# A change to a kernel

A Trainium2 kernel in raw Bass. Each change is traced through the code before it is run; then its result is given, and at the end why.

## The inputs

From the reference program:

~~~python
kernel_name = 'mk_cond_seq_d2_seqx_r2_79ede9'
~~~

The reference program's inputs, by name, type and shape:

~~~text
x: float32 [64, 128, 512]
cond_2048: float32 [64, 1024]
mask_BxSx1_fk1: float32 [64, 128, 1]
mask_BxS_ff1: float32 [64, 128]
L0_cond_ln_w: float32 [512]
L0_cond_ln_b: float32 [512]
L0_cond_Wq: float32 [512, 512]
L0_cond_bq: float32 [512]
L0_cond_Wk: float32 [512, 512]
L0_cond_bk: float32 [512]
L0_cond_Wv: float32 [512, 512]
L0_cond_bv: float32 [512]
L0_cond_W_emb: float32 [1024, 1024]
L0_cond_b_emb: float32 [1024]
L0_cond_ln2_w: float32 [512]
L0_cond_ln2_b: float32 [512]
L0_cond_W_out: float32 [512, 512]
L0_cond_b_out: float32 [512]
L1_cond_norm_w: float32 [512]
L1_cond_norm_b: float32 [512]
L1_cond_q_w: float32 [512, 512]
L1_cond_q_b: float32 [512]
L1_cond_k_w: float32 [512, 512]
L1_cond_k_b: float32 [512]
L1_cond_v_w: float32 [512, 512]
L1_cond_v_b: float32 [512]
L1_cond_emb_w: float32 [1024, 1024]
L1_cond_emb_b: float32 [1024]
L1_cond_sb_norm_w: float32 [512]
L1_cond_sb_norm_b: float32 [512]
L1_cond_out_w: float32 [512, 512]
L1_cond_out_b: float32 [512]
~~~

## The kernel

This version passes the check below. Parts that the changes do not touch are left out, as marked.

~~~python
from contextlib import ExitStack
from itertools import islice, zip_longest
import concourse.bass as bass
from concourse import mybir
F32 = mybir.dt.float32
F32R = mybir.dt.float32r
ALU = mybir.AluOpType
ACT = mybir.ActivationFunctionType
AX_X = mybir.AxisListType.X
P = 128
PAIR = 2
# ... lines 12 to 17 stand in the diff
    return pair * per + k
def f32(ap):
    return ap.bitcast(F32)
# ... lines 21 to 25 left out
def build(nc, T, out):
    x_d, cond_d = T["x"], T["cond_2048"]
    B, S, D = x_d.shape
    TE = cond_d.shape[1]
    NP = B // PAIR
    C = D // P
# ... lines 32 to 37 left out
    mask_d = nc.dram_tensor("mask_parts", [2, 2, B, S], F32).ap()
    root = ExitStack()
    with root:
        def sem(name):
            return root.enter_context(nc.semaphore(name))
        def sb(name, shape, dt=F32):
            return root.enter_context(nc.sbuf_tensor(name, shape, dt))
        ps = [root.enter_context(nc.psum_tensor(f"bank{i}", [P, 512], F32)) for i in range(8)]
        m = Tiles()
        m.w_hi = sb("w_hi", [P, 4, C, D], F32R)
        m.w_lo = sb("w_lo", [P, 4, C, D], F32R)
        m.ident = sb("ident", [P, P])
# ... lines 50 to 52 left out
        m.vec = sb("vec", [P, 64])
        m.mask_col = sb("mask_col", [P, 2, B])
        m.mask_off = sb("mask_off", [P, B])
# ... lines 56 to 58 left out
        m.eps = sb("eps", [P, 2])
        m.neg_half = sb("neg_half", [P, 2])
        m.chunk_of = sb("chunk_of", [P, 32])
        m.seen = sb("seen", [P, 1])
# ... lines 63 to 65 left out
        m.xT_hi = sb("xT_hi", [P, C, PAIR, P], F32R)
        m.xT_lo = sb("xT_lo", [P, C, PAIR, P], F32R)
# ... lines 68 to 81 left out
        m.x1 = halves(m.ends, "p (b d) -> p b d", b=PAIR)[1]
        m.v_bias_flat = sb("v_bias", [P, PAIR * D])
        m.v_bias = m.v_bias_flat[:].rearrange("p (b d) -> p b d", b=PAIR)
# ... lines 85 to 93 stand in the diff
        m.allocate = sb
# ... lines 95 to 101 stand in the diff
            vec_rows[name] = (at, n)
            at += n
        def vcol(name, c):
            r = vec_rows[name][0] + c
# ... lines 106 to 112 stand in the diff
        s1 = {n: sem("l1_" + n) for n in (
            "stats", "var", "var_eps", "rstd", "xn", "xT_ps", "xT_hi", "xT_lo", "masks", "v_bias",
            "x_biased", "qk_ps", "k", "q", "masks_in", "v_ps", "v", "s_ps", "top", "prob", "pT_ps", "pT",
            "yT_ps", "yT", "y_ps", "p_sum", "y", "y_stats", "y_var", "y_var_eps", "y_rstd", "z", "z_ps",
            "gains", "g", "tanh", "silu", "h_hi", "h_lo", "o_ps", "out", "g_last", "stored0", "stored1", "raw0", "raw1", "raw2", "raw3",
            "rows_in", "part_ps", "part", "scaled", "sum_ps", "bias", "hi", "lo_qk", "lo_vo")}
        e = [{n: sem(f"l{l}_emb_{n}") for n in ("in0", "in1", "in2", "in3", "ps", "rows", "T_ps", "scale",
                                                 "done")} for l in range(2)]
        emb_w = (T["L0_cond_W_emb"], T["L1_cond_emb_w"])
# ... lines 122 to 128 left out
        opening = first_steps(nc, m, s0, ps, T, sem, emb[0], x_d, x_in[0], mask_d, vec_rows, vcol, B, D, C, KE)
        second = layer1(nc, m, s0, s1, ps, T, emb[1], x1_d, out, x_in[1], mask_d, vec_rows, vcol, B, NP, D, C, HC,
                        H1, D1)
        layer0(nc, root, m, s0, s1, ps, T, emb[0], opening, second, x_d, x1_d, x_in[0], mask_d, B, NP, D, C, H0, D0)
def first_steps(nc, m, s, ps, T, sem, emb, x_d, x_in, mask_d, vec_rows, vcol, B, D, C, KE):
    Q, K, V, O = range(4)
    BQ, BV, BO = range(3)
# ... lines 136 to 143 stand in the diff
    mask_hi = h_flat[:, 0:2 * P].rearrange("b (l t) -> b l t", l=2)
    mask_lo = h_flat[:, 2 * P:4 * P].rearrange("b (l t) -> b l t", l=2)
    cond = m.v1[0:B, :]
    cond_tanh = m.z_flat[0:B, :]
# ... lines 148 to 155 stand in the diff
    X_BANKS = (6, 7)
# ... lines 157 to 181 stand in the diff
        for dst, src in loads:
            sp.dma_start(dst, src).then_inc(small_in, 16)
        load_rows(sp, x_d, m.xr, 0, 0, x_in)
        for n in WEIGHTS:
            sp.dma_start(raw[n], T["L0_cond_" + names[n]].rearrange("(c p) n -> p c n", p=P)).then_inc(raw_in[n], 16)
            if n == K:
                sp.dma_start(cond, T["cond_2048"]).then_inc(cond_in, 16)
        for k, name in ((BQ, "L0_cond_bq"), (BV, "L0_cond_bv"), (BO, "L0_cond_b_out")):
# ... lines 190 to 202 stand in the diff
        pool.wait_ge(made, ZEROED)
        nc.gpsimd.affine_select(out=m.ident[:], in_=m.ident[:], compare_op=ALU.not_equal, fill=1.0, base=0,
# ... lines 205 to 216 stand in the diff
        nc.gpsimd.memset(att[0:64, :, :, P:P + 1], 1.0)
        nc.gpsimd.memset(att[64:128, :, :, P + 1:P + 2], 1.0).then_inc(s["preset"], 1)
        pool.wait_ge(s["preset"], 2)
        pool.wait_ge(s["var"], 1)
        nc.gpsimd.tensor_tensor(m.ve[:], m.mv[:, :, 1], m.eps[:], ALU.add).then_inc(s["var_eps"], 1)
        pool.wait_ge(s["var_eps"], 1)
        nc.gpsimd.tensor_tensor(m.rstd[:], m.ve[:], m.neg_half[:], ALU.pow).then_inc(s["rstd"], 1)
# ... lines 224 to 229 stand in the diff
        for c in range(C):
            nc.gpsimd.tensor_tensor(m.w_lo[:, O, c, :], raw[O][:, c, :], f32(m.w_hi[:, O, c, :]),
                                    ALU.subtract).then_inc(s["out_lo"], 1)
        pool.wait_ge(s["out_lo"], C)
        yield
    def scalar(act):
        def high(n):
            act.wait_ge(raw_in[n], 16)
            if n == O:
                nc.scalar.activation(m.w_hi[:, n], raw[n], ACT.Copy).then_inc(s["split_hi"], C)
            else:
                for c in range(C):
                    nc.scalar.activation(m.w_hi[:, n, c, :], raw[n][:, c, :], ACT.Copy,
                                         scale=vcol("L0_cond_ln_w", c)).then_inc(s["split_hi"], 1)
        def part(k):
            act.wait_ge(part_ps, k + 1)
            if k == 2:
# ... lines 247 to 265 stand in the diff
            act.wait_ge(s["xT_ps"], b + 1)
            nc.scalar.activation(m.xT_hi[:, :, b, :], ps[X_BANKS[b]][:, :].rearrange("p (c t) -> p c t", c=C),
                                 ACT.Copy).then_inc(s["xT_hi"], 1)
        part(0)
# ... lines 270 to 272 left out
        part(1)
        high(V)
        high(O)
        part(2)
        act.wait_ge(cond_ps, 1)
# ... lines 278 to 284 stand in the diff
        def low(n, chunks):
            for c in chunks:
                dve.wait_ge(s["split_hi"], WEIGHTS.index(n) * C + c + 1)
                last = nc.vector.scalar_tensor_tensor(m.w_lo[:, n, c, :], raw[n][:, c, :], vcol("L0_cond_ln_w", c),
                                                      f32(m.w_hi[:, n, c, :]), ALU.mult, ALU.subtract)
# ... lines 290 to 292 left out
        dve.wait_ge(mask_ps, 1)
        nc.vector.tensor_scalar(mask_in, mask_in, -1.0, 1.0, ALU.mult, ALU.add).then_inc(mask_step, 1)
        dve.wait_ge(mask_step, 1)
        nc.vector.tensor_scalar(mask_in, mask_in, BIG, None, ALU.mult).then_inc(mask_step, 1)
        dve.wait_ge(mask_step, 2)
        nc.vector.reduce_max(mask_top, mask_in, AX_X).then_inc(mask_step, 1)
        dve.wait_ge(mask_step, 3)
        for n in range(2):
            last = nc.vector.tensor_scalar(mask_in[:, n, :], mask_in[:, n, :], mask_top[:, n:n + 1], None, ALU.subtract)
        last.then_inc(mask_step, 1)
        dve.wait_ge(mask_step, 4)
        nc.vector.tensor_copy(mask_hi, mask_in).then_inc(mask_step, 1)
        dve.wait_ge(mask_step, 5)
        nc.vector.tensor_tensor(mask_lo, mask_in, f32(mask_hi), ALU.subtract).then_inc(mask_step, 1)
        dve.wait_ge(x_in, 16)
        for b in range(PAIR):
# ... lines 309 to 315 stand in the diff
        for b in range(PAIR):
            last = nc.vector.bn_aggr(m.mv[:, b], m.stats[:, b])
        last.then_inc(s["var"], 1)
        dve.wait_ge(vec_ready, 1)
        dve.wait_ge(s["rstd"], 1)
        for b in range(PAIR):
            nc.vector.tensor_scalar(m.xn[:, b], m.xr[:, 0, b], m.mv[:, b, 0:1], m.rstd[:, b:b + 1], ALU.subtract,
                                    ALU.mult).then_inc(s["xn"], 1)
        low(K, range(C))
        for b in range(PAIR):
# ... lines 326 to 339 stand in the diff
        yield
        for k, n in ((1, BQ), (2, BV)):
            dve.wait_ge(small_in3, 48)
            dve.wait_ge(sum_ps, k + 1)
            nc.vector.tensor_tensor(m.bias_all[:, n, :], ps[SUM_BANKS[k]][:, :], m.bias_all[:, n, :],
                                    ALU.add).then_inc((s["q_bias"], s["bias_v"])[k - 1], 1)
# ... lines 346 to 348 left out
    def tensor(pe):
        def part(k):
            n = PARTS[k]
            pe.wait_ge(raw_in[n], 16)
            for c in range(C):
                last = nc.tensor.matmul(ps[PART_BANKS[k]][32 * c:32 * c + 32, :],
                                        vcol("L0_cond_ln_b", c).broadcast_to([P, 32]), raw[n][:, c, :], start=True,
                                        stop=True, tile_position=(0, 32 * c))
# ... lines 357 to 367 stand in the diff
        pe.wait_ge(mask_step, 4)
        nc.tensor.transpose(ps[2][:, 0:B], mask_in[:, 1, :], m.ident[0:B, 0:B]).then_inc(mask_ps, 1)
        for b in range(PAIR):
            pe.wait_ge(s["xn"], b + 1)
            for c in range(C):
                last = nc.tensor.transpose(ps[X_BANKS[b]][:, c * P:(c + 1) * P], m.xn[:, b, c * P:(c + 1) * P],
                                           m.ident[:])
            last.then_inc(s["xT_ps"], 1)
        pe.wait_ge(vec_ready, 2)
# ... lines 377 to 383 stand in the diff
        part(1)
        yield
        total(1)
        part(2)
        pe.wait_ge(cond_step, 1)
        pe.wait_ge(s["xT_lo"], PAIR)
        for k in range(KE):
# ... lines 391 to 397 stand in the diff
        pe.wait_ge(s["q_bias"], 1)
        total(2)
        yield
        pe.wait_ge(s["bias_v"], 1)
        pe.wait_ge(cond_ready, 1)
# ... lines 403 to 408 stand in the diff
        self.nc, self.s, self.w, self.cond_T = nc, s, w, cond_T
        self.half_gain, self.half_shift, self.ident = half_gain, half_shift, ident
        self.bias, self.norm_gain, self.norm_shift = columns
        self.B, self.D, self.C, self.KE = B, D, C, KE
        self.wide = 2 * D // self.PARTS
    def room(self, parts, spare):
        B, C, D = self.B, self.C, self.D
        self.parts = [r.rearrange("p (k f) -> p k f", k=self.KE) for r in parts]
        self.rows = spare[:, 0:D]
# ... lines 418 to 423 left out
    def products(self, pe, bank):
        last = None
        for q in range(0, self.PARTS, 2):
            for t in range(2):
                pe.wait_ge(self.s[f"in{q + t}"], 16)
            at = q // 2 * self.wide
# ... lines 430 to 436 left out
    def copy_rows(self, dve, bank):
        dve.wait_ge(self.s["ps"], 1)
        self.nc.vector.tensor_copy(self.rows, bank[:, :]).then_inc(self.s["rows"], 1)
    def turned(self, pe, bank):
        pe.wait_ge(self.s["rows"], 1)
# ... lines 442 to 444 left out
    def leave_bank(self, dve, bank):
        nc, B, C = self.nc, self.B, self.C
        dve.wait_ge(self.s["T_ps"], 1)
        for c in range(C):
            at = (c % 2) * P + (c // 2) * B
# ... lines 450 to 453 left out
    def gains(self, dve):
        nc, C = self.nc, self.C
# ... lines 456 to 463 left out
        nc.vector.tensor_scalar(self.half_shift, self.shift, 0.5, None, ALU.mult).then_inc(self.s["done"], 1)
# ... lines 465 to 469 left out
def project_features(nc, w_hi, w_lo, m, f, a_hi, a_lo, dst, C, first, last=True):
    fs = slice(f * P, (f + 1) * P)
    for c in range(C):
        yield nc.tensor.matmul(dst, w_hi[:, m, c, fs], a_hi[:, c], start=(first and c == 0), stop=False)
        yield nc.tensor.matmul(dst, w_hi[:, m, c, fs], a_lo[:, c], start=False, stop=False)
        yield nc.tensor.matmul(dst, w_lo[:, m, c, fs], a_hi[:, c], start=False, stop=(last and c == C - 1))
def turn_halves(nc, ident, banks, blocks):
    half = P // 2
    for n, src in enumerate(blocks):
        for r in range(2):
            rows = slice(half * r, half * r + half)
# ... lines 481 to 483 left out
def run(steps):
    last = None
    for last in steps:
        pass
    return last
# ... lines 489 to 494 left out
def bodies(eng, NP, body, before=None):
# ... lines 496 to 506 left out
def layer0(nc, ctx, m, s, s1, ps, T, emb, opening, second, x_d, x1_d, x_in, mask_d, B, NP, D, C, H, DH):
    Q, K, V, O = range(4)
    BQ, BV, BO = range(3)
    HB = 2
    DV = DH + 1
    DY = P + HB
    HALF = P // 2
    A_BANKS, O_BANKS, Y_BANKS = (6, 2), (4, 0), ((5, 1), (6, 7))
    X_BANKS, KEY_BANKS, QUERY_BANKS = (2, 3), (6, 7), (0, 1)
    w_hi, w_lo, ident, bias_all, mask_col, xr = m.w_hi, m.w_lo, m.ident, m.bias_all, m.mask_col, m.xr
    half_gain, half_shift, eps, neg_half, seen = m.half_gain, m.half_shift, m.eps, m.neg_half, m.seen
    xn, xT_hi, xT_lo, stats, mv, ve, rstd = m.xn, m.xT_hi, m.xT_lo, m.stats, m.mv, m.ve, m.rstd
    z, g, th, hs, h_hi, h_lo, x1, v_bias, mask_now = m.z, m.g, m.th, m.hs, m.h_hi, m.h_lo, m.x1, m.v_bias, m.mask_now
    def sb(name, shape):
        return ctx.enter_context(nc.sbuf_tensor(name, shape, F32))
    n = PAIR * D
    k_exp = m.heads[:, 0:n].rearrange("p (c b t) -> p c b t", c=C, b=PAIR)
    q_exp = m.heads[:, n:2 * n].rearrange("p (b d) -> p b d", b=PAIR)
    qT = m.heads[:, 2 * n:3 * n].rearrange("p (b c t) -> p b c t", b=PAIR, c=C)
    k_rows = m.heads[:, 3 * n:4 * n].rearrange("p (b c t) -> p b c t", b=PAIR, c=C)
# ... lines 527 to 534 stand in the diff
    q_sum = sb("q_sum", [P, PAIR, H])
    stats_y = sb("stats_y", [P, PAIR, 6])
    mv_y = sb("mv_y", [P, PAIR, 2])
# ... lines 538 to 541 left out
    LAST_O_BANKS = (5, 7)
    block = ctx.enter_context(nc.Block())
    @block.sync
# ... lines 545 to 555 stand in the diff
                sp.dma_start(x1_d[prev * PAIR + b], x1[:, b]).then_inc(stored, 16)
        def body(i, first, more, last):
            if not first:
                store(i - 1)
# ... lines 560 to 568 stand in the diff
                sp.wait_ge(emb.s["ps"], 1)
                for n, name in enumerate(("q_w", "k_w", "v_w", "out_w")):
                    sp.dma_start(m.raw[n], T["L1_cond_" + name].rearrange("(c p) n -> p c n", p=P))\
                        .then_inc(s1[f"raw{n}"], 16)
                for n, name in ((3, "v_b"), (4, "out_b")):
                    sp.dma_start(bias_all[:, n, :], T["L1_cond_" + name].rearrange("(o d) -> o d", o=1)
                                 .broadcast_to([P, D])).then_inc(s1["rows_in"], 16)
# ... lines 576 to 581 left out
    def _(pool):
        start = opening["gpsimd"](pool)
        next(start)
        following = second["gpsimd"](pool)
        def inverse_root(n, var, e, to, var_eps_sem, rstd_sem, pair):
            nc.gpsimd.tensor_tensor(e[:], var[:, :, 1], eps[:], ALU.add).then_inc(var_eps_sem, 1)
            pool.wait_ge(var_eps_sem, seq(1, pair, 1))
            nc.gpsimd.tensor_tensor(to[:], e[:], neg_half[:], ALU.pow).then_inc(rstd_sem, 1)
        def end(prev):
            pool.wait_ge(s["y_var"], seq(1, prev, 1))
            inverse_root(0, mv_y, ve_y, rstd_y, s["y_var_eps"], s["y_rstd"], prev)
# ... lines 593 to 598 stand in the diff
        def low_parts(prev):
            for b in range(PAIR):
                pool.wait_ge(s["h_hi"], seq(PAIR, prev, b + 1))
                nc.gpsimd.tensor_tensor(h_lo[:, :, b, :], hs[:, b], f32(h_hi[:, :, b, :]),
                                        ALU.subtract).then_inc(s["h_lo"], 1)
        def residual(pair, slot):
# ... lines 605 to 608 left out
        def value_bias(pair, first):
# ... lines 610 to 613 left out
            nc.gpsimd.tensor_copy(mask_now[:], mask_col[:, 0, bass.ds(pair * PAIR, PAIR)]).then_inc(s["masks"], 1)
            pool.wait_ge(s["masks"], seq(1, pair, 1))
            for b in range(PAIR):
                last = nc.gpsimd.tensor_tensor(v_bias[:, b], bias_all[:, BV, :],
                                               mask_now[:, b:b + 1].broadcast_to([P, D]), ALU.mult)
            last.then_inc(s["v_bias"], 1)
# ... lines 620 to 625 stand in the diff
                next(following)
            if first:
                residual(0, 0)
# ... lines 629 to 631 left out
            if not last:
                residual(i + 1, (i + 1) % RING)
# ... lines 634 to 644 left out
    def _(dve):
# ... lines 646 to 648 left out
        following = second["vector"](dve)
        def row_stats(pair, slot):
            dve.wait_ge(x_in, seq(16, pair, 16))
            for b in range(PAIR):
                nc.vector.bn_stats(stats[:, b], xr[:, slot, b]).then_inc(s["stats"], 1)
# ... lines 654 to 663 left out
        def x_low(pair):
            for r in range(2):
                rows = slice(HALF * r, HALF * r + HALF)
                dve.wait_ge(s["xT_hi"], seq(2, pair, r + 1))
                nc.vector.tensor_tensor(xT_lo[:, :, :, rows],
                                        ps[X_BANKS[r]][:, :].rearrange("p (c b t) -> p c b t", c=C, b=PAIR),
                                        f32(xT_hi[:, :, :, rows]), ALU.subtract).then_inc(s["xT_lo"], 1)
# ... lines 671 to 675 left out
        def end_silus(prev):
            for b in range(PAIR):
                dve.wait_ge(s["tanh"], seq(PAIR, prev, b + 1))
                nc.vector.scalar_tensor_tensor(hs[:, b], th[:, b], 1.0, g[:, b], ALU.add,
                                               ALU.mult).then_inc(s["silu"], 1)
        def end_add(prev, slot, b, bank):
            if isinstance(prev, int) and prev > 0 and b == 0:
                dve.wait_ge(stored, seq(16 * PAIR, prev - 1, 16 * PAIR))
            dve.wait_ge(s["o_ps"], seq(PAIR, prev, b + 1))
            dve.wait_ge(s["x_biased"], seq(1, prev, 1))
# ... lines 686 to 695 stand in the diff
            nc.vector.tensor_tensor(q_exp[:, b], ps[2 + b][:, :], bias_all[:, BQ, :], ALU.add).then_inc(s["q"], 1)
            dve.wait_ge(s["q"], seq(PAIR, i, b + 1))
            nc.vector.reduce_max(q_max[:, b], q3, AX_X).then_inc(s["q_max"], 1)
            dve.wait_ge(s["q_max"], seq(PAIR, i, b + 1))
            nc.vector.tensor_tensor(q3, q3, q_max[:, b].unsqueeze(2).broadcast_to([P, H, DH]),
                                    ALU.subtract).then_inc(s["q_less"], 1)
        def values(i, b):
            dve.wait_ge(s["v_bias"], seq(1, i, 1))
            dve.wait_ge(s["v_ps"], seq(PAIR, i, b + 1))
            nc.vector.scalar_tensor_tensor(v[:, b, :, 0:DH], ps[4 + b][:, :].rearrange("p (h d) -> p h d", h=H),
                                           mask_now[:, b:b + 1], v_bias[:, b].rearrange("p (h d) -> p h d", h=H),
                                           ALU.mult, ALU.add).then_inc(s["v"], 1)
# ... lines 708 to 713 left out
        def weights_of(i):
            for b in range(PAIR):
# ... lines 716 to 719 left out
                for r in range(2):
                    rows = slice(DH * r, DH * r + DH)
# ... lines 722 to 803 left out
    def _(act):
        def x_high(pair):
            act.wait_ge(s["xT_ps"], seq(PAIR, pair, PAIR))
            for r in range(2):
                nc.scalar.activation(xT_hi[:, :, :, HALF * r:HALF * r + HALF],
                                     ps[X_BANKS[r]][:, :].rearrange("p (c b t) -> p c b t", c=C, b=PAIR),
                                     ACT.Copy).then_inc(s["xT_hi"], 1)
        def key_exps(i):
            for j in range(2):
# ... lines 813 to 820 stand in the diff
            act.wait_ge(s["q_less"], seq(PAIR, i, b + 1))
            nc.scalar.activation(q_exp[:, b], q_exp[:, b], ACT.Exp).then_inc(s["q_exp"], 1)
        def gates(prev, some):
            act.wait_ge(s["gains"], seq(1, prev, 1))
            for b in some:
# ... lines 826 to 834 left out
        def h_high(prev):
            for b in range(PAIR):
                act.wait_ge(s["silu"], seq(PAIR, prev, b + 1))
                nc.scalar.activation(h_hi[:, :, b, :], hs[:, b], ACT.Copy).then_inc(s["h_hi"], 1)
        def query_T(i):
            act.wait_ge(s["q_tr"], seq(1, i, 1))
            for r in range(2):
                nc.scalar.activation(qT[:, :, :, HALF * r:HALF * r + HALF],
                                     ps[QUERY_BANKS[r]][:, :].rearrange("p (b c t) -> p b c t", b=PAIR, c=C),
                                     ACT.Copy).then_inc(s["qT"], 1)
        emit(opening["scalar"](act))
        following = second["scalar"](act)
# ... lines 847 to 875 left out
    def _(pe):
# ... lines 877 to 879 left out
        following = second["tensor"](pe)
# ... lines 881 to 890 left out
        def out_rows(prev, b, bank):
            pe.wait_ge(s["h_lo"], seq(PAIR, prev, b + 1))
            done = None
            for done in project_rows(nc, w_hi, w_lo, O, h_hi, h_lo, b, ps[bank], C):
                yield
            done.then_inc(s["o_ps"], 1)
        def keys_turned():
            banks = [ps[n] for n in KEY_BANKS]
            turn_halves(nc, ident, banks, [k_exp[:, c, b, :] for b in range(PAIR) for c in range(C)])\
                .then_inc(s["k_tr"], 1)
        def queries_turned():
            banks = [ps[n] for n in QUERY_BANKS]
            turn_halves(nc, ident, banks, [q_exp[:, b, c * P:(c + 1) * P] for b in range(PAIR) for c in range(C)])\
                .then_inc(s["q_tr"], 1)
# ... lines 905 to 915 stand in the diff
            if first:
                keys(0)
# ... lines 918 to 927 stand in the diff
                if f == 0:
                    pe.wait_ge(emb.s["scale"], 1)
# ... lines 930 to 938 stand in the diff
                next(following)
            for b in range(PAIR):
                if b == 1 and first:
                    next(start)
                if b == 1 and not first:
                    z_transposed(i - 1)
                run(project_rows(nc, w_hi, w_lo, Q, xT_hi, xT_lo, b, ps[2 + b], C)).then_inc(s["q_ps"], 1)
            if first:
                next(start)
            run(project_rows(nc, w_hi, w_lo, V, xT_hi, xT_lo, 0, ps[4], C)).then_inc(s["v_ps"], 1)
            value_steps = project_rows(nc, w_hi, w_lo, V, xT_hi, xT_lo, 1, ps[5], C)
            run(islice(value_steps, 3 * C - 1))
            pe.wait_ge(s["k_exp"], seq(2, i, 2))
            pe.wait_ge(s["q_exp"], seq(PAIR, i, PAIR))
# ... lines 953 to 956 left out
            run(value_steps).then_inc(s["v_ps"], 1)
# ... lines 958 to 969 left out
            for b in range(PAIR):
                if b == 1 and not last:
                    pe.wait_ge(s["xT_lo"], seq(2, i + 1, 2))
                elif b == 1:
                    pe.wait_ge(s1["xT_lo"], PAIR)
                for c in range(C):
                    for r in range(2):
                        rows = slice(DH * r, DH * r + DH)
                        done = nc.tensor.matmul(ps[A_BANKS[b]][rows, c * DV:(c + 1) * DV], k_rows[:, b, c, rows],
                                                v[:, b, 2 * c + r, :], start=True, stop=True,
                                                tile_position=(0, DH * r))
                done.then_inc(s["att_ps"], 1)
# ... lines 982 to 986 left out
            for b in range(PAIR):
                banks = Y_BANKS[b]
                pe.wait_ge(s["att"], seq(PAIR, i, b + 1))
                for c in range(C):
                    done = nc.tensor.matmul(ps[banks[c // 2]][:, (c % 2) * DY:(c % 2 + 1) * DY], qT[:, b, c, :],
                                            att[:, b, c, :], start=True, stop=True)
                done.then_inc(s["y_ps"], 1)
# ... lines 994 to 1005 left out
def layer1(nc, m, s0, s, ps, T, emb, x1_d, out, x_in, mask_d, vec_rows, vcol, B, NP, D, C, HC, H, DH):
    Q, K, V, O = range(4)
    BV, BO = 3, 4
    w_hi, w_lo, ident, bias_all, mask_col, xr = m.w_hi, m.w_lo, m.ident, m.bias_all, m.mask_col, m.xr
    half_gain, half_shift, eps, neg_half, seen, qk_bias = \
        m.half_gain, m.half_shift, m.eps, m.neg_half, m.seen, m.qk_bias
    xn, xT_hi, xT_lo, stats, mv, ve, rstd = m.xn, m.xT_hi, m.xT_lo, m.stats, m.mv, m.ve, m.rstd
    z, g, th, hs, h_hi, h_lo, y_out, v_bias, mask_now = m.z, m.g, m.th, m.hs, m.h_hi, m.h_lo, m.x1, m.v_bias, m.mask_now
    one_rows, chunk_of, top, mask_rows = m.one_rows, m.chunk_of, m.top, m.mask_rows1
    def sb(name, shape):
        return m.allocate(name, shape)
# ... lines 1017 to 1042 left out
        if isinstance(pair, int) and pair in (0, LAST):
            return LAST_V_BANKS if pair else FIRST_V_BANKS
        return V_BANKS
    def sync(sp):
        def load_masks(pair):
            for a in range(HC):
                sp.dma_start(f32(mask_rows[DH * a:DH * a + 2, :]),
                             mask_d[1, :, bass.ds(pair * PAIR, PAIR)].rearrange("r b t -> r (b t)"))\
                    .then_inc(s["masks_in"], 16)
# ... lines 1052 to 1054 left out
        def body(i, first, more, last):
# ... lines 1056 to 1063 left out
            if not last:
                sp.wait_ge(s["s_ps"], seq(PAIR * C, i, PAIR * C))
                sp.wait_ge(s["masks_in"], seq(16 * HC, i, 16 * HC))
# ... lines 1067 to 1085 left out
    def gpsimd(pool):
        def end_rstd(prev, b):
            pool.wait_ge(s["y_var"], seq(PAIR, prev, b + 1))
            nc.gpsimd.tensor_tensor(ve_y[:, b:b + 1], mv_y[:, b, 1:2], eps[:, 0:1], ALU.add).then_inc(s["y_var_eps"], 1)
# ... lines 1090 to 1092 left out
        def gains_of(pair, first):
            if first:
                pool.wait_ge(emb.s["done"], 1)
# ... lines 1096 to 1098 left out
            nc.gpsimd.tensor_copy(gains[:, 1], half_shift[:, 1, :, bass.ds(pair * PAIR, PAIR)]).then_inc(s["gains"], 1)
        def norm(pair):
            pool.wait_ge(s["var"], seq(1, pair, 1))
            nc.gpsimd.tensor_tensor(ve[:], mv[:, :, 1], eps[:], ALU.add).then_inc(s["var_eps"], 1)
# ... lines 1103 to 1152 left out
    def vector(dve):
# ... lines 1154 to 1167 left out
        def x_low(pair, b, banks=X_BANKS):
# ... lines 1169 to 1171 left out
        def keys_out(pair, chunks):
            banks = qk_banks(pair, K)
            for c in chunks:
                if c % 2 == 0:
                    dve.wait_ge(s["qk_ps"], seq(C, pair, c // 2 + 1))
                at = (c % 2) * PAIR * P
                done = nc.vector.tensor_scalar(qk[:, K, c].rearrange("p b t -> p (b t)"),
# ... lines 1179 to 1182 left out
        def maxima(i, b, some):
            for a in some:
                dve.wait_ge(s["s_ps"], seq(PAIR * C, i, b * C + a + 1))
                nc.vector.tensor_reduce(top[:, b, C * a:C * a + C],
                                        ps[a][:, :].rearrange("p (c t) -> p c t", c=C), AX_X, ALU.max,
                                        negate=True).then_inc(s["top"], 1)
# ... lines 1189 to 1232 left out
        def end_add(prev, slot, b, bank=O_BANK):
# ... lines 1234 to 1351 left out
    def scalar(act):
        def x_high(pair, b, banks=X_BANKS):
# ... lines 1354 to 1356 left out
        def queries_out(pair, chunks):
            banks = qk_banks(pair, Q)
            for c in chunks:
                if c % 2 == 0:
                    act.wait_ge(s["qk_ps"], seq(C, pair, 2 + c // 2 + 1))
                at = (c % 2) * PAIR * P
                done = nc.scalar.activation(qk[:, Q, c].rearrange("p b t -> p (b t)"),
                                            ps[banks[c // 2]][:, at:at + PAIR * P], ACT.Identity,
                                            bias=qk_bias[:, Q, c:c + 1])
                if c % 2:
                    done.then_inc(s["q"], 1)
        def exps(i, b, some=range(HC), turned=False):
            for a in some:
# ... lines 1370 to 1372 left out
                for c in range(C):
                    h = C * a + c
                    last = nc.scalar.activation(prob[:, a, c, :], ps[a][:, c * P:(c + 1) * P], ACT.Exp,
                                                bias=top[:, b, h:h + 1], accum_out=total[:, b, h:h + 1])
# ... lines 1377 to 1481 left out
    def tensor(pe):
        def x_transposed(pair, b, banks=X_BANKS):
# ... lines 1484 to 1492 left out
        def out_rows(prev, b, bank=O_BANK):
            pe.wait_ge(s["h_lo"], seq(PAIR, prev, b + 1))
            done = None
# ... lines 1496 to 1498 left out
        def projected(pair, n, chunks):
            banks = qk_banks(pair, n)
            for f in chunks:
                dst = ps[banks[f // 2]][:, (f % 2) * PAIR * P:(f % 2 + 1) * PAIR * P]
                done = None
# ... lines 1504 to 1507 left out
        def value_rows(i, b):
            done = None
# ... lines 1510 to 1512 left out
        def scores(i, b):
# ... lines 1514 to 1517 left out
            for a in range(HC):
                rows = slice(DH * a, DH * a + 2)
# ... lines 1520 to 1522 left out
            for c in range(C):
                for a in range(HC):
                    rows = slice(DH * a, DH * a + DH)
# ... lines 1526 to 1529 left out
        def prob_turned(i, b, some, banks=range(HC)):
# ... lines 1531 to 1699 left out
~~~

## The check

Each version is built for the chip and then run in the instruction-level simulator with its race detector on. The run must end, and the outputs must be finite and agree with the reference within bounds. A version can fail by a data race, a semaphore race, a deadlock, NaN or inf, wrong values, a read of memory that it has not written, or a refusal by the build. The simulator fills memory that was never written with NaN and refuses most reads of bytes that still belong to an earlier tile. The race detector takes semaphore waits and drains, with what follows from them, as order. Queue order serves between TensorE's matmuls and transposes, except in the row-tile case below; on another engine it does not order a compute instruction's write after an earlier compute instruction's read, whatever the distance. It also counts as data races, when nothing orders them, two engines on one PSUM bank and 32-partition quadrant, reads included; two matmuls from different row tiles of one tiling mode into one bank and quadrant; and two Pool instructions in which different Q7 cores both read or both write the same 16 partitions, the cores being counted from each operand's start partition. A wait on an engine's compute instruction covers its earlier compute instructions. Most reads of SBUF or PSUM bytes last written under another tensor's name are refused, padding included.

## Change 1, to the kernel above

~~~diff
--- before.py
+++ after.py
@@ -12,6 +12,7 @@
 RING = 3
 BIG = -1000000.0
 EPS = 1e-5
+LEAST = -3.0e38
 def load_rows(sp, x, xr, pair, slot, arrived):
     sp.dma_start(xr[:, slot], x[bass.ds(pair * PAIR, PAIR)].rearrange("b t d -> t b d")).then_inc(arrived, 16)
 def seq(per, pair, k):
@@ -85,9 +86,9 @@
         m.mask_now = sb("mask_now", [P, PAIR])
         m.heads = sb("heads", [P, 4 * PAIR * D])
         m.pairs = sb("pairs", [P, 2 * PAIR * (D + H0)])
-        m.rows = sb("rows", [P, D + RING * PAIR * P], F32R)
+        m.key_mask = sb("key_mask", [P, PAIR, P])
+        m.key_bias = sb("key_bias_cols", [P, C])
         m.v1 = sb("v1", [P, PAIR * D])
-        m.key_row = m.v_bias_flat[0:1, 4 * P:4 * P + D]
         m.mask_rows1 = sb("mask_rows1", [P, PAIR * P], F32R)
         m.one_rows = sb("one_rows", [P, P], F32R)
         m.top = sb("top", [P, PAIR, H1])
@@ -95,7 +96,7 @@
         x_in = [sem("l0_x_in"), sem("l1_x_in")]
         vec_rows = {}
         at = 0
-        for name in ("L0_cond_ln_w", "L0_cond_ln_b", "L0_cond_ln2_w", "L0_cond_ln2_b", "L0_cond_b_emb",
+        for name in ("L0_cond_ln_w", "L0_cond_ln_b", "L0_cond_bk", "L0_cond_ln2_w", "L0_cond_ln2_b", "L0_cond_b_emb",
                      "L1_cond_norm_w", "L1_cond_norm_b", "L1_cond_sb_norm_w", "L1_cond_sb_norm_b",
                      "L1_cond_emb_b", "L1_cond_q_b", "L1_cond_k_b"):
             n = T[name].shape[0] // P
@@ -106,7 +107,7 @@
             return m.vec[:, r:r + 1]
         s0 = {n: sem("l0_" + n) for n in (
             "preset", "masks_in", "masks", "v_bias", "x_biased", "stats", "var", "var_eps", "rstd", "xn", "xT_ps",
-            "xT_hi", "xT_lo", "kT_ps", "k_neg", "k_exp", "q_ps", "q", "q_max", "q_less", "q_exp", "v_ps", "v", "q_tr",
+            "xT_hi", "xT_lo", "kT_ps", "k_max", "k_top", "k_neg", "k_exp", "q_ps", "q", "q_max", "q_less", "q_exp", "v_ps", "v", "q_tr",
             "k_tr", "qT", "k_rows", "att_ps", "k_sum", "att", "y_ps", "q_sum", "y", "y_stats", "y_var", "y_var_eps",
             "y_rstd", "z", "z_ps", "gains", "g", "tanh", "silu", "h_hi", "h_lo", "o_ps", "x1", "stored", "split_hi",
             "split_lo", "out_lo", "key_bias", "q_bias", "bias_v")}
@@ -136,8 +137,9 @@
     WEIGHTS = (K, Q, V, O)
     names = ("Wq", "Wk", "Wv", "W_out")
     n_vec = sum(n for _, n in vec_rows.values())
-    vec_in = m.v_bias_flat[0:2 * C, 0:P]
-    vec_in2 = m.v_bias_flat[0:n_vec - 2 * C, P:2 * P]
+    VEC = 3 * C
+    vec_in = m.v_bias_flat[0:VEC, 0:P]
+    vec_in2 = m.v_bias_flat[0:n_vec - VEC, P:2 * P]
     mask_in = m.v_bias_flat[0:B, 2 * P:4 * P].rearrange("b (l t) -> b l t", l=2)
     mask_top = m.mask_now[0:B, :]
     h_flat = m.h_hi[0:B].rearrange("p c b t -> p (c b t)")
@@ -148,8 +150,6 @@
     half = C * D
     raw = [t.rearrange("p (c d) -> p c d", c=C)
            for t in (m.heads[:, half:2 * half], m.heads[:, 0:half], m.gates[:], m.ends[:])]
-    key_bias = m.rows[:, 0:D]
-    mask_rows = m.rows[:, D:].rearrange("p (r f) -> p r f", r=RING)
     v_tile = m.pairs[:, 0:PAIR * (D + 8)]
     att_tile = m.pairs[:, PAIR * (D + 8):]
     att = att_tile.rearrange("p (b c d) -> p b c d", b=PAIR, c=C)
@@ -157,25 +157,25 @@
     small_in, small_in2, small_in3, cond_in = sem("small_in"), sem("small_in2"), sem("small_in3"), sem("cond_in")
     raw_in = [sem(f"raw_in0_{n}") for n in range(4)]
     made = sem("made")
-    ZEROED, IDENT, CONSTS, CLEARED, ONES = 1, 2, 3, 5, 6
+    ZEROED, IDENT, CONSTS, CHUNKS = 1, 2, 3, 4
     vec_ps, vec_ready = sem("vec_ps"), sem("vec_ready")
-    mask_ps, mask_step, mask_out, mask_off_ready = sem("mask_ps"), sem("mask_step"), sem("mask_out"), sem("mask_off")
+    mask_ps, mask_step, mask_off_ready = sem("mask_ps"), sem("mask_step"), sem("mask_off")
+    mask_out, parts_out = sem("mask_out"), sem("mask_parts_out")
     tanh_ready, cond_step, cond_ps, cond_ready = sem("tanh_ready"), sem("cond_step"), sem("cond_ps"), sem("cond_ready")
-    part_ps, part_out, sum_ps, key_step = sem("part_ps0"), sem("part0"), sem("sum_ps0"), sem("key_step")
+    part_ps, part_out, sum_ps = sem("part_ps0"), sem("part0"), sem("sum_ps0")
     SPOTS = (m.bias_all[:, 4, :], m.bias_all[:, 3, :], m.bias_all[:, 4, :])
     PART_BANKS, SUM_BANKS = (4, 2, 4), (5, 3, 5)
     PARTS = (K, Q, V)
     def gain(n):
         return None if n == O else lambda c: vcol("L0_cond_ln_w", c)
     loads = [(mask_in[:, 0, :], T["mask_BxSx1_fk1"].rearrange("b s o -> b (s o)")),
-             (mask_in[:, 1, :], T["mask_BxS_ff1"]),
-             (m.key_row, T["L0_cond_bk"].rearrange("(o d) -> o d", o=1))]
+             (mask_in[:, 1, :], T["mask_BxS_ff1"])]
     loads2 = []
     for name, (r, n) in vec_rows.items():
-        if r < 2 * C:
+        if r < VEC:
             loads.append((vec_in[r:r + n, :], T[name].rearrange("(c p) -> c p", p=P)))
         else:
-            loads2.append((vec_in2[r - 2 * C:r - 2 * C + n, :], T[name].rearrange("(c p) -> c p", p=P)))
+            loads2.append((vec_in2[r - VEC:r - VEC + n, :], T[name].rearrange("(c p) -> c p", p=P)))
     def row_everywhere(name):
         return T[name].rearrange("(o d) -> o d", o=1).broadcast_to([P, D])
     def sync(sp):
@@ -190,13 +190,17 @@
             sp.dma_start(m.bias_all[:, k, :], row_everywhere(name)).then_inc(small_in3, 16)
         for dst, src in loads2:
             sp.dma_start(dst, src).then_inc(small_in2, 16)
+        sp.wait_ge(mask_step, 4)
+        sp.dma_start(mask_d[0, 0], mask_in[:, 0, :]).then_inc(mask_out, 16)
         sp.wait_ge(mask_step, 6)
         for n, part in enumerate((mask_hi, mask_lo)):
-            sp.dma_start(mask_d[:, n].rearrange("l b t -> b l t"), f32(part)).then_inc(mask_out, 16)
+            sp.dma_start(mask_d[1, n], f32(part[:, 1, :])).then_inc(parts_out, 16)
+        sp.wait_ge(mask_out, 16)
+        load_key_mask(sp, m, mask_d, 0, s["masks_in"])
         sp.wait_ge(x_in, 16)
         load_rows(sp, x_d, m.xr, 1, 1, x_in)
         emb.load(sp, range(4))
-        sp.wait_ge(mask_out, 32)
+        sp.wait_ge(parts_out, 32)
         yield
     def gpsimd(pool):
         nc.gpsimd.memset(m.ident[:], 0.0).then_inc(made, 1)
@@ -205,12 +209,7 @@
                                 pattern=[[-1, P]], channel_multiplier=1).then_inc(made, 1)
         nc.gpsimd.memset(m.eps[:], EPS)
         nc.gpsimd.memset(m.neg_half[:], -0.5).then_inc(made, 1)
-        nc.gpsimd.memset(f32(key_bias), 0.0).then_inc(made, 1)
-        nc.gpsimd.memset(f32(mask_rows), 1.0).then_inc(made, 1)
-        pool.wait_ge(made, CLEARED)
-        nc.gpsimd.memset(f32(key_bias[64:65, :]), 1.0)
-        nc.gpsimd.memset(f32(key_bias[96:97, :]), 1.0).then_inc(made, 1)
-        pool.wait_ge(made, ONES)
+        pool.wait_ge(made, CONSTS)
         nc.gpsimd.memset(v_tile, 1.0)
         nc.gpsimd.memset(att_tile, 0.0).then_inc(s["preset"], 1)
         pool.wait_ge(s["preset"], 1)
@@ -224,6 +223,7 @@
         nc.gpsimd.memset(f32(m.one_rows[:]), 1.0).then_inc(s["preset"], 1)
         pool.wait_ge(s["preset"], 2)
         pool.wait_ge(small_in3, 48)
+        pool.wait_ge(mask_out, 16)
         yield
         pool.wait_ge(raw_in[O], 16)
         pool.wait_ge(s["split_hi"], 4 * C)
@@ -247,19 +247,12 @@
                 act.wait_ge(sum_ps, 1)
             nc.scalar.activation(SPOTS[k], ps[PART_BANKS[k]][:, :], ACT.Copy).then_inc(part_out, 1)
         act.wait_ge(vec_ps, 1)
-        nc.scalar.activation(m.vec[:, 0:2 * C], ps[4][:, 0:2 * C], ACT.Copy).then_inc(vec_ready, 1)
+        nc.scalar.activation(m.vec[:, 0:VEC], ps[4][:, 0:VEC], ACT.Copy).then_inc(vec_ready, 1)
         act.wait_ge(mask_ps, 1)
         nc.scalar.activation(m.mask_col[:], ps[5][:, 0:2 * B].rearrange("p (l b) -> p l b", l=2),
                              ACT.Copy).then_inc(vec_ready, 1)
         act.wait_ge(mask_ps, 2)
         nc.scalar.activation(m.mask_off[:], ps[2][:, 0:B], ACT.Copy).then_inc(mask_off_ready, 1)
-        act.wait_ge(mask_step, 6)
-        act.wait_ge(made, ONES)
-        for pair in range(2):
-            for n, rows in enumerate((mask_hi, mask_lo)):
-                r = 64 + 32 * n
-                act.dma_start(f32(mask_rows[r:r + 1, pair, :]).rearrange("o (b t) -> o b t", b=PAIR),
-                              f32(rows[pair * PAIR:(pair + 1) * PAIR, 0, :])).then_inc(s["masks_in"], 16)
         act.wait_ge(vec_ready, 2)
         high(K)
         for b in range(PAIR):
@@ -278,7 +271,7 @@
         nc.scalar.activation(m.cond_T[:], ps[6][:, 0:KE * B].rearrange("p (k b) -> p k b", k=KE),
                              ACT.Copy, scale=0.5).then_inc(cond_ready, 1)
         act.wait_ge(vec_ps, 2)
-        nc.scalar.activation(m.vec[:, 2 * C:n_vec], ps[7][:, 0:n_vec - 2 * C],
+        nc.scalar.activation(m.vec[:, VEC:n_vec], ps[7][:, 0:n_vec - VEC],
                              ACT.Copy).then_inc(vec_ready, 1)
         yield
     def vector(dve):
@@ -309,7 +302,7 @@
             nc.vector.bn_stats(m.stats[:, b], m.xr[:, 0, b]).then_inc(s["stats"], 1)
         dve.wait_ge(made, IDENT)
         nc.vector.reduce_sum(m.chunk_of[:], m.ident[:].rearrange("p (a r) -> p r a", a=4), AX_X)\
-            .then_inc(s["key_bias"], 1)
+            .then_inc(made, 1)
         dve.wait_ge(s["stats"], PAIR)
         dve.wait_ge(made, CONSTS)
         nc.vector.tensor_copy(m.seen[:], m.eps[:, 0:1])
@@ -326,14 +319,10 @@
             dve.wait_ge(s["xT_hi"], b + 1)
             nc.vector.tensor_tensor(m.xT_lo[:, :, b, :], ps[X_BANKS[b]][:, :].rearrange("p (c t) -> p c t", c=C),
                                     f32(m.xT_hi[:, :, b, :]), ALU.subtract).then_inc(s["xT_lo"], 1)
-        dve.wait_ge(made, ONES)
         dve.wait_ge(sum_ps, 1)
-        nc.vector.tensor_tensor(m.key_row, ps[SUM_BANKS[0]][0:1, :], m.key_row, ALU.add).then_inc(key_step, 1)
-        dve.wait_ge(key_step, 1)
-        nc.vector.tensor_copy(key_bias[0:1, :], m.key_row).then_inc(key_step, 1)
-        dve.wait_ge(key_step, 2)
-        nc.vector.tensor_tensor(key_bias[32:33, :], m.key_row, f32(key_bias[0:1, :]),
-                                ALU.subtract).then_inc(s["key_bias"], 1)
+        r = vec_rows["L0_cond_bk"][0]
+        nc.vector.tensor_tensor(m.key_bias[:], ps[SUM_BANKS[0]][:, 0:C], m.vec[:, r:r + C],
+                                ALU.add).then_inc(s["key_bias"], 1)
         low(Q, range(C))
         dve.wait_ge(tanh_ready, 1)
         nc.vector.scalar_tensor_tensor(cond_tanh, cond_tanh, 1.0, cond, ALU.add, ALU.mult).then_inc(cond_step, 1)
@@ -357,11 +346,17 @@
             last.then_inc(part_ps, 1)
         def total(k):
             pe.wait_ge(part_out, k + 1)
+            if k == 0:
+                for f in range(C):
+                    last = nc.tensor.matmul(ps[SUM_BANKS[k]][:, f:f + 1], SPOTS[k][:, f * P:(f + 1) * P],
+                                            m.chunk_of[:, 0:1], start=True, stop=True)
+                last.then_inc(sum_ps, 1)
+                return
             nc.tensor.matmul(ps[SUM_BANKS[k]][:, :], m.chunk_of[:, 0:1].broadcast_to([P, P]), SPOTS[k], start=True,
                              stop=True).then_inc(sum_ps, 1)
         pe.wait_ge(made, IDENT)
         pe.wait_ge(small_in, 16 * len(loads))
-        nc.tensor.transpose(ps[4][:, 0:2 * C], vec_in, m.ident[0:2 * C, 0:2 * C]).then_inc(vec_ps, 1)
+        nc.tensor.transpose(ps[4][:, 0:VEC], vec_in, m.ident[0:VEC, 0:VEC]).then_inc(vec_ps, 1)
         for n in range(2):
             last = nc.tensor.transpose(ps[5][:, n * B:(n + 1) * B], mask_in[:, n, :], m.ident[0:B, 0:B])
         last.then_inc(mask_ps, 1)
@@ -377,7 +372,7 @@
         part(0)
         pe.wait_ge(s["split_lo"], 1)
         yield
-        pe.wait_ge(s["key_bias"], 1)
+        pe.wait_ge(made, CHUNKS)
         total(0)
         yield
         pe.wait_ge(mask_off_ready, 1)
@@ -391,7 +386,7 @@
             last = nc.tensor.transpose(ps[6][:, k * B:(k + 1) * B], cond_tanh[:, k * P:(k + 1) * P], m.ident[0:B, 0:B])
         last.then_inc(cond_ps, 1)
         pe.wait_ge(small_in2, 16 * len(loads2))
-        rest = n_vec - 2 * C
+        rest = n_vec - VEC
         nc.tensor.transpose(ps[7][:, 0:rest], vec_in2, m.ident[0:rest, 0:rest]).then_inc(vec_ps, 1)
         pe.wait_ge(s["split_lo"], 2)
         yield
@@ -403,6 +398,9 @@
         pe.wait_ge(s["split_lo"], 3)
         yield
     return dict(sync=sync, gpsimd=gpsimd, scalar=scalar, vector=vector, tensor=tensor)
+def load_key_mask(sp, m, mask_d, pair, arrived):
+    sp.dma_start(m.key_mask[:], mask_d[0, 0, bass.ds(pair * PAIR, PAIR)].unsqueeze(0).broadcast_to([P, PAIR, P]))\
+        .then_inc(arrived, 16)
 class Embedding:
     PARTS = 4
     def __init__(self, nc, s, w, cond_T, half_gain, half_shift, ident, columns, B, D, C, KE):
@@ -527,8 +525,8 @@
     n = PAIR * H * DV
     v = m.pairs[:, 0:n].rearrange("p (b h d) -> p b h d", b=PAIR, h=H)
     att = m.pairs[:, n:n + PAIR * C * DY].rearrange("p (b c d) -> p b c d", b=PAIR, c=C)
-    key_bias = m.rows[:, 0:D]
-    mask_rows = m.rows[:, D:].rearrange("p (r f) -> p r f", r=RING)
+    k_max = sb("k_max", [P, C, PAIR])
+    k_top = sb("k_top", [P, C, PAIR])
     k_neg = sb("k_neg", [P, C, PAIR])
     q_max = sb("q_max", [P, PAIR, H])
     k_sum = sb("k_sum", [P, PAIR, C])
@@ -545,11 +543,6 @@
     def _(sp):
         emit(opening["sync"](sp))
         following = second["sync"](sp)
-        def load_masks(pair, slot):
-            for n, r in enumerate((64, 96)):
-                sp.dma_start(f32(mask_rows[r:r + 1, slot, :]),
-                             mask_d[0, n, bass.ds(pair * PAIR, PAIR)].rearrange("b t -> (b t)").unsqueeze(0))\
-                    .then_inc(s["masks_in"], 16)
         def store(prev):
             for b in range(PAIR):
                 sp.wait_ge(s["x1"], seq(PAIR, prev, b + 1))
@@ -560,9 +553,15 @@
                 sp.wait_ge(stored, seq(16 * PAIR, i - 1, 16 * PAIR))
             if more:
                 sp.wait_ge(x_in, seq(16, i, 32))
-                sp.wait_ge(s["masks_in"], seq(32, i, 64))
+                sp.wait_ge(s["k_max"], seq(2, i, 2))
+                sp.wait_ge(s["masks_in"], seq(16, i, 16))
                 load_rows(sp, x_d, xr, i + 2, (i + 2) % RING, x_in)
-                load_masks(i + 2, (i + 2) % RING)
+                load_key_mask(sp, m, mask_d, i + 1, s["masks_in"])
+            elif not last:
+                sp.wait_ge(s["k_max"], seq(2, i, 2))
+                sp.wait_ge(s["masks_in"], seq(16, i, 16))
+                load_key_mask(sp, m, mask_d, i + 1, s["masks_in"])
+                next(following)
             else:
                 next(following)
             if first:
@@ -593,6 +592,17 @@
             pool.wait_ge(emb.s["done"], 1)
             nc.gpsimd.tensor_copy(gains[:, 0], half_gain[:, 0, :, bass.ds(prev * PAIR, PAIR)])
             nc.gpsimd.tensor_copy(gains[:, 1], half_shift[:, 0, :, bass.ds(prev * PAIR, PAIR)]).then_inc(s["gains"], 1)
+        def key_shift(pair):
+            if isinstance(pair, int) and pair == 0:
+                pool.wait_ge(s["key_bias"], 1)
+            for j in range(2):
+                some = slice(2 * j, 2 * j + 2)
+                bias = m.key_bias[:, some].unsqueeze(2).broadcast_to([P, 2, PAIR])
+                pool.wait_ge(s["k_max"], seq(2, pair, j + 1))
+                nc.gpsimd.tensor_tensor(k_top[:, some, :], k_max[:, some, :], bias, ALU.add).then_inc(s["k_top"], 1)
+                pool.wait_ge(s["k_top"], seq(2, pair, j + 1))
+                nc.gpsimd.tensor_tensor(k_neg[:, some, :], bias, k_top[:, some, :],
+                                        ALU.subtract).then_inc(s["k_neg"], 1)
         def norm(pair):
             pool.wait_ge(s["var"], seq(1, pair, 1))
             inverse_root(1, mv, ve, rstd, s["var_eps"], s["rstd"], pair)
@@ -620,6 +630,7 @@
         def body(i, first, more, last):
             if not first:
                 end(i - 1)
+            key_shift(i)
             if not last:
                 norm(i + 1)
             else:
@@ -686,10 +697,17 @@
             nc.vector.tensor_tensor(x1[:, b], ps[bank][:, :], xr[:, slot, b], ALU.add).then_inc(s["x1"], 1)
         def key_maxima(i):
             for j in range(2):
+                if j == 0:
+                    dve.wait_ge(s["masks_in"], seq(16, i, 16))
                 dve.wait_ge(s["kT_ps"], seq(2, i, j + 1))
-                nc.vector.tensor_reduce(k_neg[:, 2 * j:2 * j + 2, :],
-                                        ps[j][:, :].rearrange("p (c b t) -> p c b t", c=2, b=PAIR), AX_X, ALU.max,
-                                        negate=True).then_inc(s["k_neg"], 1)
+                nc.vector.tensor_copy(seen[:], eps[:, 0:1])
+                for c in (2 * j, 2 * j + 1):
+                    for b in range(PAIR):
+                        at = (c - 2 * j) * PAIR * P + b * P
+                        last = nc.vector.tensor_tensor_reduce(k_exp[:, c, b, :], ps[j][:, at:at + P],
+                                                              m.key_mask[:, b, :], 1.0, LEAST, ALU.add, ALU.max,
+                                                              accum_out=k_max[:, c, b:b + 1])
+                last.then_inc(s["k_max"], 1)
         def query_shift(i, b):
             q3 = q_exp[:, b].rearrange("p (h d) -> p h d", h=H)
             dve.wait_ge(s["q_ps"], seq(PAIR, i, b + 1))
@@ -813,8 +831,7 @@
                 act.wait_ge(s["k_neg"], seq(2, i, j + 1))
                 for c in (2 * j, 2 * j + 1):
                     for b in range(PAIR):
-                        at = (c - 2 * j) * PAIR * P + b * P
-                        last = nc.scalar.activation(k_exp[:, c, b, :], ps[j][:, at:at + P], ACT.Exp,
+                        last = nc.scalar.activation(k_exp[:, c, b, :], k_exp[:, c, b, :], ACT.Exp,
                                                     bias=k_neg[:, c, b:b + 1])
                 last.then_inc(s["k_exp"], 1)
         def query_exps(i, b):
@@ -905,11 +922,7 @@
         def body(i, first, more, last):
             def keys(f):
                 dst = ps[f // 2][:, (f % 2) * PAIR * P:(f % 2 + 1) * PAIR * P]
-                run(project_features(nc, w_hi, w_lo, K, f, xT_hi, xT_lo, dst, C, True, False))
-            def key_biases(f):
-                dst = ps[f // 2][:, (f % 2) * PAIR * P:(f % 2 + 1) * PAIR * P]
-                done = nc.tensor.matmul(dst, key_bias[:, f * P:(f + 1) * P], mask_rows[:, i % RING, :],
-                                        start=False, stop=True)
+                done = run(project_features(nc, w_hi, w_lo, K, f, xT_hi, xT_lo, dst, C, True))
                 if f % 2:
                     done.then_inc(s["kT_ps"], 1)
             pe.wait_ge(s["xT_lo"], seq(PAIR, i, PAIR))
@@ -918,10 +931,6 @@
                 next(start)
                 keys(2)
                 next(start)
-                pe.wait_ge(s["masks_in"], 64)
-                pe.wait_ge(s["key_bias"], 2)
-                key_biases(0)
-                key_biases(2)
             for f in range(C):
                 if first and f % 2 == 0:
                     continue
@@ -930,9 +939,6 @@
                 if f == 2 and not first:
                     pe.wait_ge(s["y"], seq(PAIR, i - 1, 1))
                 keys(f)
-                if f == 0:
-                    pe.wait_ge(s["masks_in"], seq(32, i, 32))
-                key_biases(f)
             if first:
                 next(start)
             elif isinstance(i, int):
~~~

### Trace

1. The hunks, in order.
 - Constant `LEAST = -3.0e38`.
 - `m.rows` and `m.key_row` go; `m.key_mask` [128,2,128] and `m.key_bias` [128,4] arrive.
 - `L0_cond_bk` joins `vec_rows` third; `s0` gains `k_max`, `k_top`.
 - `VEC = 3 * C` replaces `2 * C` in the loads, transposes and copies.
 - In `made`, the numbers become `ZEROED, IDENT, CONSTS, CHUNKS = 1, 2, 3, 4`; `key_step` goes, `parts_out` arrives.
 - sync: `mask_d[0, 0]` is stored on `mask_out`, `mask_d[1, n]` on `parts_out`, then `load_key_mask`.
 - gpsimd: the row memsets go; a wait on `mask_out` is added before the yield.
 - scalar: the two-pair mask DMAs go.
 - vector: the `chunk_of` reduce now increments `made`; key bias becomes one [128,4] add.
 - tensor: `total(0)` is four one-column matmuls; the wait becomes `made >= CHUNKS`.
 - layer0: `k_max`, `k_top`, `key_shift` on Pool, `tensor_tensor_reduce` on DVE, in-place exps, and `key_biases` gone.

2. Vector table. With D=512 and C=4, the first three names take rows 0..11, so `VEC`=12, and all twelve rows lie below it. A table of 64 columns must hold `n_vec`: 12 + 4+4+8 + 16 + 8+4+4 = 60 if the embedding biases have 2D entries. The second part is 48 rows in `vec_in2`. The first load list has 2 masks and 3 vectors, and PE waits `16 * len(loads)`. These agree. `m.vec[:, r:r + C]` with r=8 is covered by `dve.wait_ge(vec_ready, 1)`.

3. Mask store. `sp.wait_ge(mask_step, 4)` comes after the subtract of the top; the later DVE steps only read `mask_in`. Could Pool overwrite `mask_in`, which lies in `v_bias_flat`, while the DMA reads? The added `pool.wait_ge(mask_out, 16)` precedes `value_bias`. The read back into `key_mask` follows `sp.wait_ge(mask_out, 16)`, so DRAM is ordered too.

4. Semaphore `made`. The Pool increments are the `ident` memset (1), `affine_select` (2) and the `neg_half` memset (3). The new fourth is on DVE:
 `dve.wait_ge(made, IDENT)` then `reduce_sum(m.chunk_of...).then_inc(made, 1)`.
 DVE thus needs only the value 2 before it adds one. Is Pool's third increment always earlier? The waits in front of it on DVE are `small_in`, `mask_ps`, `mask_step` and `x_in`; they trace to PE's `made >= IDENT` and `small_in`, to DVE itself, and to DMAs. None rests on `memset(m.neg_half...)`. So two increments, Pool's third and DVE's, are unordered from value 2.

5. The waits on value 3. DVE runs `dve.wait_ge(stats, PAIR)`, `dve.wait_ge(made, CONSTS)`, then `tensor_copy(m.seen[:], m.eps[:, 0:1])`. With Pool at 2 and its own reduce done, `made` is 3, so the wait is met without the `eps` memset having finished. In the earlier form the reduce went to `key_bias`, and 3 could only mean Pool's constants. Pool's new `pool.wait_ge(made, CONSTS)` has the same flaw: DVE's increment can meet it, and that increment is not ordered with the wait. In time, Pool's memsets come well before the x load lands, so values would be right; order by semaphore is still missing. `made >= CHUNKS` itself needs all four increments and is sound.
 Finding: a wait for 3 that either of two increments can meet.

6. Waits on 1 and 2. Pool's `ZEROED` precedes its own second increment. PE's `IDENT` wait precedes the transpose that gives `mask_ps`, which DVE waits for before its increment. Those are unaffected.

7. `total(0)`. `chunk_of[:,0:1]` is one at partitions 0, 32, 64 and 96, so each matmul sums the four part rows for 128 features into column f of bank 3. Each `start=True` clears bits over the bank; the PSUM page of the Trainium skill says data stays, and nothing here accumulates afterwards. DVE reads after `sum_ps >= 1`.

8. Key groups. First pair: keys 0 and 2, then 1 and 3, with increments at f=1 and f=3; a middle pair runs 0,1,2,3. Each quarter's group now stops at its last matmul before the next group of its bank opens, so no `first_mm` breaks a live sum. `key_maxima` waits `seq(2, i, j + 1)`: 1 and 2 for pair 0, 3 and 4 for pair 1.

9. `k_exp` as scratch. For pair 0 it covers `heads[:, 0:1024]`, part of raw K. Readers there are ACT's `high(K)`, DVE's `low(K)` and PE's `part(0)`; PE waits `split_lo >= 1` and then issues the keys, so `kT_ps` closes them all, DVE's own reads included. For pair 1, `keys_turned` of pair 0 is earlier in PE's queue and is covered by `kT_ps`. PSUM banks 0 and 1: PE rewrites them for `queries_turned` after `k_exp`, which descends from `k_neg`, `k_top`, `k_max`. Operands: one PSUM and one SBUF input on DVE, and Pool's operands are all SBUF.

10. `key_mask` reuse. Body 0 waits `k_max >= 2` and `masks_in >= 16`, then loads pair 1; DVE for pair 1 waits 32. A middle body does likewise, the next to last takes the `elif`, and the last loads nothing. `k_max`, `k_top` and `k_neg` are overwritten only after `kT_ps` of the next pair, which follows `k_exp`. Nothing opens there.

11. Pool's `key_shift(i)` sits before `norm(i + 1)`. The DVE body order around `key_maxima` is left out; the printed waits show no cycle. Arithmetic: `exp(k + mask + bias - (max + bias))` matches the biased softmax. SBUF shrinks, since 5120 bytes of rows per partition give way to about 1 KiB.

12. Weighing. The forecast is a semaphore race on `made` at value 3, present on every schedule as missing order; a possible data race on `eps` follows from it and ranks behind. Should the detector follow only the increments actually seen in time, the version would likely pass, since masks, banks and scratch all close.

Verdict before the run: it fails with a semaphore race (chance of passing: 14 in 100).

### Result

The version failed with a semaphore race.

~~~text
SemaphoreRace: DVE (I-701) increments semaphore 241:made from 3 to 4 and is not ordered after Pool (I-318)'s wait for it >= 3, which can be met by Pool (I-316) (incremented it to 3) and also by this update: on hardware the wait may pass after either.
~~~

## Trying a fix

Step 5 of the trace found it: Pool's I-318 waits for `made` >= 3, met by its own I-316, while DVE's I-701 `reduce_sum` needs only `IDENT` = 2. Making DVE wait for `CONSTS` orders its increment after all three counted ones.

~~~diff
--- before.py
+++ after.py
@@ -301,5 +301,5 @@
         for b in range(PAIR):
             nc.vector.bn_stats(m.stats[:, b], m.xr[:, 0, b]).then_inc(s["stats"], 1)
-        dve.wait_ge(made, IDENT)
+        dve.wait_ge(made, CONSTS)
         nc.vector.reduce_sum(m.chunk_of[:], m.ident[:].rearrange("p (a r) -> p r a", a=4), AX_X)\
             .then_inc(made, 1)
~~~

DVE's increment now follows every increment that a wait for 1, 2 or 3 counts, so it can only make 4; DVE's later `CONSTS` wait is covered too. Pool reaches 3 without needing DVE, so no cycle arises, and `CHUNKS` still counts four. The risk is a second fault hidden in the key path, such as an unordered reuse of `k_exp` or `key_mask`; the printed waits appear to close those, so a pass is favoured. Chance of passing: 77 in 100.

The patched version failed with a data race.

~~~text
RaceCondition: Single-core race (core 0)
WRITE(seen) without proper synchronization with prior op WRITE(seen) which is DVE instruction #28, but this WRITE is only synchronized with DVE instructions through #21.
Prior Instruction I-738 : DVE TensorCopy wait:S[l0_kT_ps]>=1 out=[dt.float32@seen_set:[[1, 128], [1, 1]]] in=[dt.float32@eps_set:[[2, 128], [1, 1]]] 
Current Instruction I-744 : DVE TensorCopy wait:S[l0_kT_ps]>=2 out=[dt.float32@seen_set:[[1, 128], [1, 1]]] in=[dt.float32@eps_set:[[2, 128], [1, 1]]] 
~~~

### A second try, on top of the first

The first fault is gone: the `made` message no longer appears, and another it hid shows. `key_maxima` copies `eps` into `seen` for j=0 (I-738, `kT_ps` >= 1) and again for j=1 (I-744, `kT_ps` >= 2). Neither PE increment descends from DVE #28: recounting, #21 is the last opening `xT_lo`, so two writes of `seen` lack order. Two columns of a new tile separate them and touch no other user of `seen`; the next pair's `kT_ps` follows `k_exp`. The same count shows a like slip: `raw[Q]` is `heads[:, 0:half]`, not K as step 9 says, and `k_exp` overlies chunks 0 and 1, read by `low(Q)`, #23 to #26. DVE must wait for `split_lo` >= 2 before writing there.

~~~diff
--- before.py
+++ after.py
@@ -528,4 +528,5 @@
     k_max = sb("k_max", [P, C, PAIR])
     k_top = sb("k_top", [P, C, PAIR])
+    k_seen = sb("k_seen", [P, 2])
     k_neg = sb("k_neg", [P, C, PAIR])
     q_max = sb("q_max", [P, PAIR, H])
@@ -700,6 +701,8 @@
                 if j == 0:
                     dve.wait_ge(s["masks_in"], seq(16, i, 16))
+                if isinstance(i, int) and i == 0 and j == 0:
+                    dve.wait_ge(s["split_lo"], 2)
                 dve.wait_ge(s["kT_ps"], seq(2, i, j + 1))
-                nc.vector.tensor_copy(seen[:], eps[:, 0:1])
+                nc.vector.tensor_copy(k_seen[:, j:j + 1], eps[:, 0:1])
                 for c in (2 * j, 2 * j + 1):
                     for b in range(PAIR):
~~~

The two copies now write different bytes, and the wait on `split_lo` orders `low(Q)` before the first scratch write; both counted increments precede it in DVE's queue, so no cycle arises. Eight bytes per partition fit in the room that `m.rows` gave back. What remains is a hazard in left-out lines, likely another DVE or Pool reuse in the key path, and the untested values; a pass is still favoured. Chance of passing: 72 in 100.

The patched version passed the check.

The run confirms the patched version in the simulator; it was not run on a chip. The patch cures both reported faults and keeps the change, but DVE must now finish `low(Q)` before its first write to the `k_exp` scratch. The second try is wrong about the weights: with `Q, K, V, O = range(4)`, `raw[Q]` is `heads[:, half:2 * half]` and `raw[K]` is `heads[:, 0:half]`. The scratch overlies chunks 0 and 1 of raw K, whose readers `kT_ps` closes, and `low(Q)` reads other bytes. So the scratch does not need the wait on `split_lo`; the increments of `split_lo` stand in left-out lines. The two columns of `k_seen` remove the overlap that the second message reports. In the patched version both copies write the same constant, so no printed line shows that the overlap could have changed a result. DVE's second `dve.wait_ge(made, CONSTS)` is now redundant.

## Why change 1 failed

Two rules decide the case. By the check and the settled rule on counts, an increment that a wait did not count, and that could meet it in place of one it counted, must be ordered after that wait or after the increments it counted. Before the change Pool alone raised `made`, and the reduce signalled `key_bias`.

Also by the check, queue order on DVE does not order a write after an earlier read, and the second message applies the same to two writes. Where the bytes overlap, a wait or a drain must supply that order. In the earlier kernel `key_maxima` had no copy into `seen`, and its reduce read PSUM and wrote `k_neg`; ACT wrote `k_exp` only after waiting for `k_neg`.

On a chip the first wait can pass early too. It likely costs no value (not run): DVE may copy `eps` into `m.seen` before the memset lands, but no line reads `m.seen`, and Pool's own later use of the constants stays on the same cores.

The trace in hindsight. Steps 4 and 5 decided the first run: they found two incrementers of `made` and two waits at 3, and the message names Pool's wait, which step 5 listed second.

Step 7 is false in "into column f of bank 3": `SUM_BANKS = (5, 3, 5)`, so `total(0)` writes bank 5. No step followed the new copies into `seen`, which the second run reported, so step 12's "would likely pass" does not hold.

Step 2's row count of 60 assumed that the embedding biases hold 2D entries; step 10 rested on the left-out `bodies` for which trips take `elif`, and step 11 on the left-out body order. Step 5's timing remark, "well before the x load lands", is a guess.

The unordered read of `eps` in step 12 is gone from the patched version, where DVE's increment comes after all of Pool's. The first result settles the detector doubt of step 12.

To carry over. When a signal is moved onto a semaphore that another engine already counts, list every wait at each value and check that its count cannot be reached by the new increment in place of the one meant. When new writes are added on DVE, look up which earlier DVE accesses to the same bytes a wait really covers.
